# A change to a kernel

A Trainium2 kernel in raw Bass. Each change is traced through the code before it is run; then its result is given, and at the end why.

## The inputs

From the reference program:

~~~python
kernel_name = 'mk_xattn_ffn_d1_seqx_r8_ee8f6a'
~~~

The reference program's inputs, by name, type and shape:

~~~text
x: float32 [4, 256, 128]
ctx_1024: float32 [4, 256, 128]
L0_xattn_Wq: float32 [128, 128]
L0_xattn_bq: float32 [128]
L0_xattn_Wk: float32 [128, 128]
L0_xattn_bk: float32 [128]
L0_xattn_Wv: float32 [128, 128]
L0_xattn_bv: float32 [128]
L0_xattn_Er: float32 [256, 8]
L0_ffn_gate: float32 [128, 8]
L0_ffn_W1: float32 [8, 128, 256]
L0_ffn_b1: float32 [8, 256]
L0_ffn_W2: float32 [8, 256, 128]
L0_ffn_b2: float32 [8, 128]
~~~

## The kernel

This version passes the check below. Parts that the changes do not touch are left out, as marked.

~~~python
from contextlib import ExitStack
import numpy as np
import concourse.bass as bass
from concourse import mybir
F32 = mybir.dt.float32
BF16 = mybir.dt.bfloat16
ALU = mybir.AluOpType
ACT = mybir.ActivationFunctionType
AX = mybir.AxisListType
B, S, D, H, DH = 4, 256, 128, 16, 8
E, HID = 8, 256
P = 128
TILES = B * S // P
ROWS = 8
GROUPS = 4
BLOCK = ROWS * GROUPS
# ... lines 17 to 46 stand in the diff
LN_T, KV, Q, Q_T, ROWS_0, ROWS_1, ROWS_2, ROWS_3 = range(8)
VALUES_T, LN2_T, GATE, GATE_T = range(4)
VW = 32
def build(nc, t):
    ctx = ExitStack()
    with ctx:
        def sb(name, shape, dt=F32):
            return ctx.enter_context(nc.sbuf_tensor(name, shape, dt))
        def ps(name, shape, dt=F32):
            return ctx.enter_context(nc.psum_tensor(name, shape, dt))
        def sem(name):
            return ctx.enter_context(nc.semaphore(name))
        x_sb = sb("x_sb", [P, TILES, D])
        ctxT = sb("ctxT", [D, B * S])
# ... lines 61 to 80 stand in the diff
        b2_sb = sb("b2_sb", [E, D])
        gate_sb = sb("gate_sb", [D, E])
        stats = sb("stats", [P, TILES, 6])
        mean_var = sb("mean_var", [P, TILES, 2])
        var_eps = sb("var_eps", [P, TILES])
        rstd = sb("rstd", [P, TILES])
        minus_half = sb("minus_half", [P, TILES])
        xn = sb("xn", [P, TILES, D])
        xnT = sb("xnT", [D, S])
        kT = sb("kT", [D, B, S])
        v_one = sb("v_one", [P, TILES, H, VW])
# ... lines 92 to 98 stand in the diff
        probsT = sb("probsT", [P, 3, H, P])
        inv_sum = sb("inv_sum", [P, H])
        pv_sb = sb("pv_sb", [P, H // 4, P])
        attn = sb("attn", [P, H, DH])
        x1 = sb("x1", [P, TILES, D])
        stats2 = sb("stats2", [P, 6])
        mean_var2 = sb("mean_var2", [P, 2])
# ... lines 106 to 112 stand in the diff
        gate_exp = sb("gate_exp", [P, E])
        gate_sum = sb("gate_sum", [P, 1])
        diff = sb("diff", [P, E, E])
        above = sb("above", [P, E, E])
        rank = sb("rank", [P, E])
        picked = sb("picked", [P, E])
        picked_sum = sb("picked_sum", [P, 1])
# ... lines 120 to 144 stand in the diff
        prep_done = sem("prep_done")
        prep_copied = sem("prep_copied")
        rows_copied = sem("rows_copied")
# ... lines 148 to 152 left out
        exp_done = sem("exp_done")
        turned = sem("turned")
        turned_copied = sem("turned_copied")
# ... lines 156 to 161 left out
        bias2_done = sem("bias2_done")
        bias2_added = sem("bias2_added")
        tile_done = sem("tile_done")
        tile_copied = sem("tile_copied")
        top_ready = sem("top_ready")
        gate_exp_ready = sem("gate_exp_ready")
        gates_ready = sem("gates_ready")
        h_done = sem("h_done")
        relu_done = sem("relu_done")
        expert_done = sem("expert_done")
        added = sem("added")
        dve_chain = sem("dve_chain")
# ... lines 174 to 212 stand in the diff
                    pool.wait_ge(prep_copied, 4 * (u // 2) + Q + 1)
                if u >= 2:
                    pool.wait_ge(prep_done, 8 * (u // 2 - 1) + (ROWS_1 if s == 0 else ROWS_3) + 1)
                pool.tensor_tensor(
                    q_expand[:, s, :, :].rearrange("p h (r d) -> p h r d", r=ROWS),
                    q_sb[:, s, :].rearrange("p (h d) -> p h d", h=H).unsqueeze(2).to_broadcast([P, H, ROWS, DH]),
                    row_mask.unsqueeze(1).unsqueeze(3).to_broadcast([P, H, ROWS, DH]),
                    ALU.mult).then_inc(expanded, 1)
            def heads1(b):
                pool.wait_ge(prep_copied, 4 * b + Q_T + 1)
                pool.tensor_tensor(
                    q_heads[:, b % 2, 1, :, :, :],
                    qT[:, 1, :].rearrange("p (g r) -> p g r", r=ROWS).unsqueeze(2).to_broadcast([P, P // ROWS, H, ROWS]),
                    head_mask.unsqueeze(1).unsqueeze(3).to_broadcast([P, P // ROWS, H, ROWS]),
                    ALU.mult).then_inc(heads1_ready, 1)
# ... lines 228 to 237 stand in the diff
                    expand(2 * b + 3)
                power(2 * b)
                if b + 1 < B:
                    heads1(b + 1)
                power(2 * b + 1)
        @block.tensor
        def _(pe):
# ... lines 245 to 270 stand in the diff
                        mm = pe.transpose(prep_ps[:, s * P:(s + 1) * P], q_sb[:, s, :], ident)
                else:
                    i = step - ROWS_0
                    s = i // 2
                    if i == 0:
                        pe.wait_ge(prep_copied, 4 * b + 4)
                    else:
                        pe.wait_ge(rows_copied, 4 * b + i)
                    pe.wait_ge(expanded, 2 * b + s + 1)
                    for j in range(4):
                        h = 8 * (i % 2) + 2 * j
                        pair = q_expand[:, s, h:h + 2, :].rearrange("p h c -> p (h c)")
                        mm = pe.transpose(prep_ps[:, j * P:(j + 1) * P], pair, ident)
                mm.then_inc(prep_done, 1)
            def scores(n):
                b, k = divmod(n, PER_BATCH)
                s = k // PER_TILE
                if k % PER_TILE == 0:
                    pe.wait_ge(rows_copied, 4 * b + 2 * s + 2)
                    if s == 0:
                        pe.wait_ge(heads0_ready, b + 1)
# ... lines 292 to 317 stand in the diff
                for c, key0, keys in units_of(n):
                    unit = UNITS_BEFORE[n] + c
                    if unit >= 2:
                        pe.wait_ge(turned_copied, unit - 1)
                    for g in range(GROUPS):
                        mm = pe.transpose(pt[unit % 2][0:keys, g * P:(g + 1) * P],
                                          probs[:, n % 3, g, key0:key0 + keys], ident)
                    mm.then_inc(turned, 1)
            def values(u):
                b, s = divmod(u, 2)
# ... lines 328 to 335 stand in the diff
                        for q in range(4):
                            mm = pe.matmul(tile_ps[VW * q:VW * (q + 1), P * m:P * (m + 1)],
                                           v_one[:, 2 * b + c, 4 * m + q, :], probsT[:, s + c, 4 * m + q, :],
                                           start=(c == 0), stop=(c == s), tile_position=(0, VW * q))
                mm.then_inc(pv_done, 1)
            def tile(u, step):
                if step == VALUES_T:
                    pe.wait_ge(pv_copied, u + 1)
                    for m in range(H // 4):
                        mm = pe.transpose(tile_ps[:, P * m:P * (m + 1)], pv_sb[:, m, :], ident)
                elif step == LN2_T:
                    pe.wait_ge(pv_used, u + 1)
                    pe.wait_ge(xn2_ready, u + 1)
                    mm = pe.transpose(tile_ps[:, 0:P], xn2[:, :], ident)
# ... lines 350 to 431 stand in the diff
                    act.wait_ge(turned, UNITS_BEFORE[n - 2])
                keys = BLOCK * (n % PER_BATCH + 1)
                for g in range(GROUPS):
                    last = act.activation(probs[:, n % 3, g, 0:keys], sc[n % 2][:, g, 0:keys], ACT.Exp,
                                          bias=neg_max[:, n % 4, g:g + 1])
                last.then_inc(exp_done, 1)
            def values_out(u):
                act.wait_ge(pv_done, u + 1)
                act.activation(pv_sb[:, :, :].rearrange("p m n -> p (m n)"), tile_ps[:, :], ACT.Copy
                               ).then_inc(pv_copied, 1)
            def gate_exponents(u):
# ... lines 443 to 475 stand in the diff
            def link(ins):
                chain[0] += 1
                ins.then_inc(dve_chain, 1)
                dve.wait_ge(dve_chain, chain[0])
            def prep_out(b, step):
                dve.wait_ge(prep_done, 8 * b + step + 1)
                if step == LN_T:
# ... lines 483 to 494 stand in the diff
                    dve.tensor_copy(qT[:, :, :].rearrange("p s n -> p (s n)"), prep_ps[:, 0:S]
                                    ).then_inc(prep_copied, 1)
            def heads0(b):
                dve.wait_ge(prep_copied, 4 * b + 4)
                dve.tensor_tensor(
                    q_heads[:, b % 2, 0, :, :, :],
                    qT[:, 0, :].rearrange("p (g r) -> p g r", r=ROWS).unsqueeze(2).to_broadcast([P, P // ROWS, H, ROWS]),
                    head_mask.unsqueeze(1).unsqueeze(3).to_broadcast([P, P // ROWS, H, ROWS]),
                    ALU.mult).then_inc(heads0_ready, 1)
            def maxima(n):
                dve.wait_ge(scores_done, n + 1)
                keys = BLOCK * (n % PER_BATCH + 1)
                dve.tensor_reduce(neg_max[:, n % 4, :], sc[n % 2][:, :, 0:keys], AX.X, ALU.max,
                                  negate=True).then_inc(max_ready, 1)
            def turned_out(n):
                k = n % PER_BATCH
                q0 = BLOCK * (k % PER_TILE)
# ... lines 512 to 517 stand in the diff
                                    ).then_inc(turned_copied, 1)
            def residual(u):
                dve.wait_ge(tile_done, 4 * u + VALUES_T + 1)
                pv = tile_ps[:, :].rearrange("p (h c) -> p h c", h=H)
                link(dve.reciprocal(inv_sum[:, :], pv[:, :, DH]))
                dve.tensor_tensor(attn[:, :, :], pv[:, :, 0:DH],
                                  inv_sum[:, :].unsqueeze(2).to_broadcast([P, H, DH]), ALU.mult).then_inc(pv_used, 1)
# ... lines 525 to 529 left out
                dve.tensor_scalar(var_eps2[:, :], mean_var2[:, 1:2], EPS, None, ALU.add).then_inc(var2_ready, 1)
            def norm2(u):
                dve.wait_ge(rstd2_ready, u + 1)
                if u:
                    dve.wait_ge(tile_done, 4 * (u - 1) + LN2_T + 1)
                dve.tensor_scalar(xn2[:, :], x1[:, u, :], mean_var2[:, 0:1], rstd2[:, 0:1], ALU.subtract,
                                  ALU.mult).then_inc(xn2_ready, 1)
            def tile_out(u, step):
                dve.wait_ge(tile_done, 4 * u + step + 1)
# ... lines 539 to 556 stand in the diff
                link(dve.scalar_tensor_tensor(out=above[:, :, :], in0=diff[:, :, :], scalar=-1.0, in1=tie_tri,
                                              op0=ALU.mult, op1=ALU.is_lt))
                link(dve.tensor_reduce(rank[:, :], above[:, :, :], AX.X, ALU.add))
                dve.wait_ge(gate_exp_ready, u + 1)
                link(dve.scalar_tensor_tensor(out=picked[:, :], in0=rank[:, :], scalar=2.0, in1=gate_exp[:, :],
                                              op0=ALU.is_lt, op1=ALU.mult, accum_out=picked_sum[:, :]))
# ... lines 563 to 635 stand in the diff
    from concourse.bass_utils import run_bass_kernel_spmd
    a = lambda v: np.ascontiguousarray(np.asarray(v))
    arrays = {
        "x": a(x),
        "ctxT": a(np.asarray(ctx_1024).reshape(B * S, D).T),
# ... lines 641 to 661 left out
~~~

## The check

Each version is built for the chip and then run in the instruction-level simulator with its race detector on. The run must end, and the outputs must be finite and agree with the reference within bounds. A version can fail by a data race, a semaphore race, a deadlock, NaN or inf, wrong values, a read of memory that it has not written, or a refusal by the build. The simulator fills memory that was never written with NaN and refuses most reads of bytes that still belong to an earlier tile.

## Change 1, to the kernel above

~~~diff
--- before.py
+++ after.py
@@ -17,30 +17,28 @@
 BLOCKS = B * S // BLOCK
 PER_BATCH = S // BLOCK
 PER_TILE = P // BLOCK
-PAIRS = 2
-BLOCKS_PAIR = BLOCKS // PAIRS
-TILES_PAIR = TILES // PAIRS
 CHUNKS = 2 * E
+K_ROWS = ROWS * DH + ROWS
+ER_W = S + BLOCK
 MASKED = -1e30
 EPS = 1e-5
 SCALE = float(DH) ** -0.5
 TIE = 1.2e-38
-HT_BUFS = 6
+HT_BUFS = 3
 def shape_constants():
     part = np.arange(P)
     row_mask = (part[:, None] % ROWS == np.arange(ROWS)).astype(np.float32)
     head_mask = (part[:, None] // DH == np.arange(H)).astype(np.float32)
-    col_row = np.tile(np.arange(ROWS), H)
-    mask_rows = (np.arange(ROWS)[:, None] == col_row).astype(np.float32)
-    mask_keys = np.where(np.arange(BLOCK)[None, :] > np.arange(ROWS)[:, None], MASKED, 0.0).astype(np.float32)
+    mask_rows = (np.arange(ROWS)[:, None] == np.tile(np.arange(ROWS), H)).astype(np.float32)
+    mask_er = np.where(np.arange(ER_W)[None, :] - np.arange(ROWS)[:, None] >= S, MASKED, 0.0).astype(np.float32)
     i, j = np.meshgrid(np.arange(E), np.arange(E), indexing="ij")
     tie = np.broadcast_to(np.where(j < i, TIE, 0.0).astype(np.float32).reshape(1, E * E), (P, E * E))
     wide = np.concatenate([np.eye(P, dtype=np.float32), row_mask, head_mask, tie], axis=1)
-    return {"const_wide": np.ascontiguousarray(wide),
-            "const_mask": np.ascontiguousarray(np.concatenate([mask_rows, mask_keys], axis=1))}
+    return {"const_wide": np.ascontiguousarray(wide), "const_rows": mask_rows, "const_er": mask_er}
 def units_of(n):
     keys = BLOCK * (n % PER_BATCH + 1)
     return [(c, c * P, min(P, keys - c * P)) for c in range((keys + P - 1) // P)]
+FFN_AFTER = [8 * b + 13 for b in range(B - 2)]
 UNITS_BEFORE = [0]
 for _n in range(BLOCKS):
     UNITS_BEFORE.append(UNITS_BEFORE[-1] + len(units_of(_n)))
@@ -61,20 +59,16 @@
         wqT = sb("wqT", [D, D])
         wkT = sb("wkT", [D, D])
         wvT = sb("wvT", [D, D])
-        bq_row = sb("bq_row", [1, D])
-        bv_row = sb("bv_row", [1, D])
+        bq_all = sb("bq_all", [P, D])
+        bq_scaled = sb("bq_scaled", [P, D])
+        bv_all = sb("bv_all", [P, D])
         bk_col = sb("bk_col", [D, 1])
-        ones_row = sb("ones_row", [1, P])
-        er_shift = sb("er_shift", [ROWS * DH, S + ROWS])
+        er_shift = sb("er_shift", [K_ROWS, ER_W])
         wide = sb("wide", [P, P + ROWS + H + E * E])
         ident = wide[:, 0:P]
         row_mask = wide[:, P:P + ROWS]
         head_mask = wide[:, P + ROWS:P + ROWS + H]
         tie_tri = wide[:, P + ROWS + H:].rearrange("p (i j) -> p i j", i=E)
-        mask_f32 = sb("mask_f32", [ROWS, P + BLOCK])
-        mask_b16 = sb("mask_b16", [ROWS, P + BLOCK], BF16)
-        mask_rows = mask_b16[:, 0:P]
-        mask_keys = mask_b16[:, P:P + BLOCK]
         w1 = sb("w1", [D, E, HID])
         w2 = sb("w2", [P, CHUNKS, D])
         b1_col = sb("b1_col", [P, CHUNKS])
@@ -92,7 +86,7 @@
         q_sb = sb("q_sb", [P, 2, D])
         qT = sb("qT", [D, 2, P])
         q_expand = sb("q_expand", [P, 2, H, ROWS * DH])
-        q_rows = sb("q_rows", [ROWS * DH, 2, 2, P // ROWS, H, ROWS])
+        q_rows = sb("q_rows", [K_ROWS, 2, 2, P // ROWS, H, ROWS])
         q_heads = sb("q_heads", [D, 2, 2, P // ROWS, H, ROWS])
         neg_max = sb("neg_max", [P, 4, GROUPS])
         probs = sb("probs", [P, 3, GROUPS, S])
@@ -106,7 +100,7 @@
         var_eps2 = sb("var_eps2", [P, 1])
         rstd2 = sb("rstd2", [P, 1])
         xn2 = sb("xn2", [P, D])
-        xn2T = sb("xn2T", [D, TILES_PAIR, P])
+        xn2T = sb("xn2T", [D, 4, P])
         logits = sb("logits", [P, E])
         sorted8 = sb("sorted8", [P, E])
         neg_top = sb("neg_top", [P, 1])
@@ -120,25 +114,28 @@
         inv_gate_sum = sb("inv_gate_sum", [P, 1])
         denom = sb("denom", [P, 1])
         inv_denom = sb("inv_denom", [P, 1])
-        gates = sb("gates", [P, TILES_PAIR, E])
-        gatesT = sb("gatesT", [E, TILES_PAIR, P])
-        hT = sb("hT", [P, HT_BUFS, TILES_PAIR * P])
+        gates = sb("gates", [P, 4, E])
+        gatesT = sb("gatesT", [E, 4, P])
+        hT = sb("hT", [P, HT_BUFS, 2, S])
         sc = [ps(f"sc{i}", [P, GROUPS, S]) for i in range(2)]
         pt = [ps(f"pt{i}", [P, GROUPS * P]) for i in range(2)]
         tile_ps = ps("tile_ps", [P, 512])
         prep_ps = ps("prep_ps", [P, 512])
-        h_ps = [sc[0][:, 2 * i:2 * i + 2, :].rearrange("p a b -> p (a b)") for i in range(2)]
-        o_ps = [sc[1][:, 2 * i:2 * i + 2, :].rearrange("p a (c d) -> p (a c) d", d=D) for i in range(2)]
+        h_ps = [sc[0][:, 2 * i:2 * i + 2, :] for i in range(2)]
+        o_ps = [sc[1][:, 2 * i, :].rearrange("p (s d) -> p s d", d=D) for i in range(2)]
         x_loaded = sem("x_loaded")
+        rest_loaded = sem("rest_loaded")
         const_loaded = sem("const_loaded")
         er_loaded = sem("er_loaded")
+        mask_loaded = sem("mask_loaded")
         wq_loaded = sem("wq_loaded")
         kv_loaded = sem("kv_loaded")
+        bias_loaded = sem("bias_loaded")
         ffn_loaded = sem("ffn_loaded")
         stored = sem("stored")
         er_zeroed = sem("er_zeroed")
         filled = sem("filled")
-        mask_ready = sem("mask_ready")
+        bq_ready = sem("bq_ready")
         var_ready = sem("var_ready")
         rstd_ready = sem("rstd_ready")
         xn_ready = sem("xn_ready")
@@ -174,39 +171,34 @@
         block = ctx.enter_context(nc.Block())
         @block.sync
         def _(sp):
-            sp.dma_start(x_sb[:, :, :], t["x"].rearrange("b (s p) d -> p (b s) d", p=P)).then_inc(x_loaded, 16)
+            x_in = t["x"].rearrange("b (s p) d -> p (b s) d", p=P)
+            out = t["out"].rearrange("b (s p) d -> p (b s) d", p=P)
+            sp.dma_start(x_sb[:, 0:2, :], x_in[:, 0:2, :]).then_inc(x_loaded, 16)
             sp.dma_start(wqT[:, :], t["wqT"]).then_inc(wq_loaded, 16)
-            sp.dma_start(bq_row[:, :], t["bq"]).then_inc(wq_loaded, 16)
             sp.dma_start(ctxT[:, :], t["ctxT"]).then_inc(kv_loaded, 16)
-            sp.dma_start(wkT[:, :], t["wkT"]).then_inc(kv_loaded, 16)
-            sp.dma_start(wvT[:, :], t["wvT"]).then_inc(kv_loaded, 16)
-            sp.dma_start(bk_col[:, :], t["bk"]).then_inc(kv_loaded, 16)
-            sp.dma_start(bv_row[:, :], t["bv"]).then_inc(kv_loaded, 16)
+            sp.dma_start(x_sb[:, 2:TILES, :], x_in[:, 2:TILES, :]).then_inc(rest_loaded, 16)
             sp.wait_ge(er_zeroed, 1)
             for r in range(ROWS):
                 sp.dma_start(er_shift[DH * r:DH * (r + 1), r:r + S], t["erT"]).then_inc(er_loaded, 16)
+            sp.dma_start(er_shift[ROWS * DH:K_ROWS, :], t["const_er"]).then_inc(er_loaded, 16)
             sp.dma_start(w1[:, :, :], t["w1"].rearrange("e d h -> d e h")).then_inc(ffn_loaded, 16)
             sp.dma_start(w2[:, :, :], t["w2"].rearrange("e (c p) d -> p (e c) d", p=P)).then_inc(ffn_loaded, 16)
             sp.dma_start(b1_col[:, :], t["b1T"]).then_inc(ffn_loaded, 16)
             sp.dma_start(b2_sb[:, :], t["b2"]).then_inc(ffn_loaded, 16)
             sp.dma_start(gate_sb[:, :], t["gate"]).then_inc(ffn_loaded, 16)
-            out = t["out"].rearrange("b (s p) d -> p (b s) d", p=P)
-            for pair in range(PAIRS):
-                sp.wait_ge(added, E * (pair + 1))
-                u0 = TILES_PAIR * pair
-                sp.dma_start(out[:, u0:u0 + TILES_PAIR, :], x1[:, u0:u0 + TILES_PAIR, :]).then_inc(stored, 16)
-            sp.wait_ge(stored, 16 * PAIRS)
+            for b in range(B):
+                sp.wait_ge(added, E * (b + 1))
+                sp.dma_start(out[:, 2 * b:2 * b + 2, :], x1[:, 2 * b:2 * b + 2, :]).then_inc(stored, 16)
+            sp.wait_ge(stored, 16 * B)
         @block.gpsimd
         def _(pool):
             pool.memset(er_shift[:, :], 0.0).then_inc(er_zeroed, 1)
             pool.memset(minus_half[:, :], -0.5).then_inc(filled, 1)
-            pool.memset(ones_row[:, :], 1.0).then_inc(filled, 1)
+            pool.wait_ge(filled, 1)
+            pool.wait_ge(var_ready, 1)
+            pool.tensor_tensor(rstd[:, 0:2], var_eps[:, 0:2], minus_half[:, 0:2], ALU.pow).then_inc(rstd_ready, 1)
             pool.memset(v_one[:, :, :, DH:DH + 1], 1.0).then_inc(filled, 1)
             pool.memset(v_one[:, :, :, DH + 1:VW], 0.0).then_inc(filled, 1)
-            pool.memset(probsT[:, :, :, :], 0.0).then_inc(filled, 1)
-            pool.wait_ge(filled, 1)
-            pool.wait_ge(var_ready, 1)
-            pool.tensor_tensor(rstd[:, :], var_eps[:, :], minus_half[:, :], ALU.pow).then_inc(rstd_ready, 1)
             def expand(u):
                 s = u % 2
                 if s == 0:
@@ -228,10 +220,15 @@
             def power(u):
                 pool.wait_ge(var2_ready, u + 1)
                 pool.tensor_tensor(rstd2[:, :], var_eps2[:, :], minus_half[:, 0:1], ALU.pow).then_inc(rstd2_ready, 1)
-            pool.wait_ge(const_loaded, 32)
+            pool.wait_ge(const_loaded, 16)
             expand(0)
             expand(1)
+            pool.wait_ge(var_ready, 2)
+            pool.tensor_tensor(rstd[:, 2:TILES], var_eps[:, 2:TILES], minus_half[:, 2:TILES], ALU.pow
+                               ).then_inc(rstd_ready, 1)
             heads1(0)
+            pool.memset(probsT[:, 0, :, :], 0.0).then_inc(filled, 1)
+            pool.memset(probsT[:, 2, :, :], 0.0).then_inc(filled, 1)
             for b in range(B):
                 if b + 1 < B:
                     expand(2 * b + 2)
@@ -245,26 +242,25 @@
             def prep(b, step):
                 base = 8 * b
                 if step == LN_T:
-                    pe.wait_ge(xn_ready, TILES)
+                    pe.wait_ge(xn_ready, 2 * b + 2)
                     if b > 0:
                         pe.wait_ge(rows_copied, 4 * b)
                     for s in range(2):
                         mm = pe.transpose(prep_ps[:, s * P:(s + 1) * P], xn[:, 2 * b + s, :], ident)
                 elif step == KV:
                     pe.wait_ge(prep_copied, 4 * b + KV)
-                    pe.wait_ge(kv_loaded, 80)
+                    pe.wait_ge(kv_loaded, 48)
                     pe.matmul(prep_ps[:, 0:S], wkT[:, :], ctxT[:, b * S:(b + 1) * S], start=True, stop=True)
                     for s in range(2):
                         out = prep_ps[:, S + s * P:S + (s + 1) * P]
-                        pe.matmul(out, ctxT[:, b * S + s * P:b * S + (s + 1) * P], wvT[:, :], start=True, stop=False)
-                        mm = pe.matmul(out, ones_row[:, :], bv_row[:, :], start=False, stop=True)
+                        mm = pe.matmul(out, ctxT[:, b * S + s * P:b * S + (s + 1) * P], wvT[:, :],
+                                       start=True, stop=True)
                 elif step == Q:
                     pe.wait_ge(prep_copied, 4 * b + Q)
-                    pe.wait_ge(wq_loaded, 32)
+                    pe.wait_ge(wq_loaded, 16)
                     for s in range(2):
                         out = prep_ps[:, s * P:(s + 1) * P]
-                        pe.matmul(out, xnT[:, s * P:(s + 1) * P], wqT[:, :], start=True, stop=False)
-                        mm = pe.matmul(out, ones_row[:, :], bq_row[:, :], start=False, stop=True)
+                        mm = pe.matmul(out, xnT[:, s * P:(s + 1) * P], wqT[:, :], start=True, stop=True)
                 elif step == Q_T:
                     pe.wait_ge(prep_copied, 4 * b + Q_T)
                     for s in range(2):
@@ -292,26 +288,26 @@
                     else:
                         pe.wait_ge(heads1_ready, b + 1)
                 if n == 0:
-                    pe.wait_ge(er_loaded, 16 * ROWS)
-                    pe.wait_ge(mask_ready, 1)
+                    pe.wait_ge(er_loaded, 16 * (ROWS + 1))
+                    pe.wait_ge(mask_loaded, 16)
                 if n >= 2:
                     pe.wait_ge(exp_done, n - 1)
-                if n % BLOCKS_PAIR == 0 and n:
-                    pair = n // BLOCKS_PAIR
-                    pe.wait_ge(relu_done, CHUNKS * pair)
-                    pe.wait_ge(added, E * pair)
+                if n > FFN_AFTER[0]:
+                    ffns = sum(n > at for at in FFN_AFTER)
+                    pe.wait_ge(relu_done, E * ffns)
+                    pe.wait_ge(added, E * ffns)
                 keys = BLOCK * (k + 1)
                 for g in range(GROUPS):
                     row0 = BLOCK * k + ROWS * g
                     seen = row0 + ROWS
                     group = (row0 - P * s) // ROWS
-                    pe.matmul(sc[n % 2][:, g, 0:seen], q_rows[:, b % 2, s, group, :, :].rearrange("p h r -> p (h r)"),
-                              er_shift[:, S - 1 - row0:S - 1 - row0 + seen],
+                    pe.matmul(sc[n % 2][:, g, 0:keys],
+                              q_rows[:, b % 2, s, group, :, :].rearrange("p h r -> p (h r)"),
+                              er_shift[:, S - 1 - row0:S - 1 - row0 + keys],
                               start=True, stop=False, skip_group_check=True)
-                    pe.matmul(sc[n % 2][:, g, 0:seen], q_heads[:, b % 2, s, group, :, :].rearrange("p h r -> p (h r)"),
-                              kT[:, b, 0:seen], start=False, stop=False, skip_group_check=True)
-                    mm = pe.matmul(sc[n % 2][:, g, row0:keys], mask_rows, mask_keys[:, 0:keys - row0],
-                                   start=False, stop=True, skip_group_check=True)
+                    mm = pe.matmul(sc[n % 2][:, g, 0:seen],
+                                   q_heads[:, b % 2, s, group, :, :].rearrange("p h r -> p (h r)"),
+                                   kT[:, b, 0:seen], start=False, stop=True, skip_group_check=True)
                 mm.then_inc(scores_done, 1)
             def turn(n):
                 pe.wait_ge(exp_done, n + 1)
@@ -328,8 +324,8 @@
                 pe.wait_ge(turned_copied, UNITS_BEFORE[PER_TILE * (u + 1)])
                 if u:
                     pe.wait_ge(tile_copied, 3 * u)
-                if u % TILES_PAIR == 0 and u:
-                    pe.wait_ge(bias2_added, u // TILES_PAIR)
+                if u == 0:
+                    pe.wait_ge(filled, 5)
                 pe.wait_ge(prep_copied, 4 * b + KV + 1)
                 for m in range(H // 4):
                     for c in range(s + 1):
@@ -350,82 +346,115 @@
                 elif step == GATE:
                     pe.wait_ge(tile_copied, 3 * u + 1)
                     pe.wait_ge(ffn_loaded, 80)
-                    mm = pe.matmul(tile_ps[:, 0:E], xn2T[:, u % TILES_PAIR, :], gate_sb[:, :], start=True, stop=True)
+                    mm = pe.matmul(tile_ps[:, 0:E], xn2T[:, u % 4, :], gate_sb[:, :], start=True, stop=True)
                 else:
                     pe.wait_ge(tile_copied, 3 * u + 2)
                     pe.wait_ge(gates_ready, u + 1)
-                    mm = pe.transpose(tile_ps[0:E, 0:P], gates[:, u % TILES_PAIR, :], ident)
+                    mm = pe.transpose(tile_ps[0:E, 0:P], gates[:, u % 4, :], ident)
                 mm.then_inc(tile_done, 1)
-            def bias2(pair):
-                pe.wait_ge(tile_copied, 3 * TILES_PAIR * (pair + 1))
-                for tt in range(TILES_PAIR):
-                    mm = pe.matmul(tile_ps[:, D * tt:D * (tt + 1)], gatesT[:, tt, :], b2_sb[:, :],
+            def bias2(b):
+                pe.wait_ge(tile_copied, 3 * (2 * b + 2))
+                pe.wait_ge(added, E * b)
+                for s in range(2):
+                    mm = pe.matmul(o_ps[1][:, s, :], gatesT[:, (2 * b + s) % 4, :], b2_sb[:, :],
                                    start=True, stop=True)
                 mm.then_inc(bias2_done, 1)
-            def hidden(pair, c):
-                i = CHUNKS * pair + c
+            def hidden(b, e):
+                i = E * b + e
+                if e == 0:
+                    pe.wait_ge(tile_copied, 3 * (2 * b + 1) + 1)
                 if i >= 2:
                     pe.wait_ge(relu_done, i - 1)
-                mm = pe.matmul(h_ps[c % 2], w1[:, c // 2, P * (c % 2):P * (c % 2 + 1)],
-                               xn2T[:, :, :].rearrange("p t n -> p (t n)"), start=True, stop=True)
+                tok = xn2T[:, (2 * b) % 4:(2 * b) % 4 + 2, :].rearrange("p t n -> p (t n)")
+                for c in range(2):
+                    mm = pe.matmul(h_ps[i % 2][:, c, :], w1[:, e, P * c:P * (c + 1)], tok, start=True, stop=True)
                 mm.then_inc(h_done, 1)
-            def experts(pair, e):
-                i = E * pair + e
-                pe.wait_ge(relu_done, CHUNKS * pair + 2 * e + 2)
+            def expert(b, e):
+                i = E * b + e
+                pe.wait_ge(relu_done, i + 1)
+                if e == 0:
+                    pe.wait_ge(exp_done, min(FFN_AFTER[b] + 1 if b < len(FFN_AFTER) else BLOCKS, BLOCKS))
+                if e == 1:
+                    pe.wait_ge(bias2_added, b + 1)
                 if i >= 2:
                     pe.wait_ge(added, i - 1)
-                for tt in range(TILES_PAIR):
+                for s in range(2):
                     for c in range(2):
-                        mm = pe.matmul(o_ps[e % 2][:, tt, :],
-                                       hT[:, (2 * e + c) % HT_BUFS, tt * P:(tt + 1) * P],
+                        mm = pe.matmul(o_ps[i % 2][:, s, :], hT[:, i % HT_BUFS, c, s * P:(s + 1) * P],
                                        w2[:, 2 * e + c, :], start=(c == 0), stop=(c == 1))
                 mm.then_inc(expert_done, 1)
-            pe.wait_ge(const_loaded, 32)
-            pe.wait_ge(filled, 5)
+            def ffn(b):
+                hidden(b, 0)
+                hidden(b, 1)
+                expert(b, 0)
+                bias2(b)
+                for e in range(1, E):
+                    if e + 1 < E:
+                        hidden(b, e + 1)
+                    expert(b, e)
+            pe.wait_ge(const_loaded, 16)
             for step in range(8):
                 prep(0, step)
-            for pair in range(PAIRS):
-                first = BLOCKS_PAIR * pair
-                for n in range(first, first + BLOCKS_PAIR):
-                    scores(n)
-                    if n // PER_BATCH + 1 < B:
-                        prep(n // PER_BATCH + 1, n % PER_BATCH)
-                    u, step = divmod(n - 5, PER_TILE)
-                    if u >= TILES_PAIR * pair:
-                        tile(u, step)
-                    if n > first:
-                        turn(n - 1)
-                        if n % PER_TILE == 0:
-                            values(n // PER_TILE - 1)
-                last = TILES_PAIR * (pair + 1) - 1
-                turn(first + BLOCKS_PAIR - 1)
-                tile(last - 1, GATE_T)
-                values(last)
-                tile(last, VALUES_T)
-                tile(last, LN2_T)
-                tile(last, GATE)
-                hidden(pair, 0)
-                hidden(pair, 1)
-                tile(last, GATE_T)
-                hidden(pair, 2)
-                bias2(pair)
-                hidden(pair, 3)
-                for e in range(E):
-                    experts(pair, e)
-                    if e + 2 < E:
-                        hidden(pair, 2 * e + 4)
-                        hidden(pair, 2 * e + 5)
+            for n in range(BLOCKS):
+                scores(n)
+                if n // PER_BATCH + 1 < B:
+                    prep(n // PER_BATCH + 1, n % PER_BATCH)
+                u, at = divmod(n - 5, PER_TILE)
+                if at == 0 and u > 0:
+                    tile(u - 1, GATE_T)
+                if at > 0 and u >= 0:
+                    tile(u, at - 1)
+                if n:
+                    turn(n - 1)
+                if at == 0 and u >= 0:
+                    values(u)
+                if n in FFN_AFTER:
+                    ffn(FFN_AFTER.index(n))
+            b = B - 2
+            u = TILES - 2
+            turn(BLOCKS - 1)
+            tile(u, GATE)
+            hidden(b, 0)
+            hidden(b, 1)
+            tile(u, GATE_T)
+            expert(b, 0)
+            bias2(b)
+            hidden(b, 2)
+            values(u + 1)
+            expert(b, 1)
+            for e, step in ((3, VALUES_T), (4, LN2_T), (5, GATE), (6, GATE_T)):
+                hidden(b, e)
+                tile(u + 1, step)
+                expert(b, e - 1)
+            hidden(b, 7)
+            expert(b, 6)
+            hidden(b + 1, 0)
+            expert(b, 7)
+            hidden(b + 1, 1)
+            expert(b + 1, 0)
+            bias2(b + 1)
+            for e in range(1, E):
+                if e + 1 < E:
+                    hidden(b + 1, e + 1)
+                expert(b + 1, e)
         @block.scalar
         def _(act):
             act.dma_start(wide[:, :], t["const_wide"]).then_inc(const_loaded, 16)
-            act.dma_start(mask_f32[:, :], t["const_mask"]).then_inc(const_loaded, 16)
+            act.dma_start(wkT[:, :], t["wkT"]).then_inc(kv_loaded, 16)
+            act.dma_start(wvT[:, :], t["wvT"]).then_inc(kv_loaded, 16)
+            act.dma_start(bq_all[:, :], t["bq"].partition_broadcast(P)).then_inc(bias_loaded, 16)
+            act.dma_start(bv_all[:, :], t["bv"].partition_broadcast(P)).then_inc(bias_loaded, 16)
+            act.dma_start(bk_col[:, :], t["bk"]).then_inc(bias_loaded, 16)
+            act.dma_start(q_rows[ROWS * DH:K_ROWS, :, :, :, :, :].rearrange("p a s g h r -> p (a s g) (h r)"),
+                          t["const_rows"].unsqueeze(1).to_broadcast([ROWS, 4 * P // ROWS, P])
+                          ).then_inc(mask_loaded, 16)
             def rows_out(b, i):
                 act.wait_ge(prep_done, 8 * b + ROWS_0 + i + 1)
                 s, h0 = i // 2, 8 * (i % 2)
                 src = prep_ps[:, :].rearrange("p (j g r) -> p j g r", j=4, r=ROWS)
                 dst = q_rows[:, b % 2, s, :, h0:h0 + 8, :].rearrange("p g (j o) r -> p o j g r", o=2)
-                act.activation(dst[:, 0, :, :, :], src[0:64, :, :, :], ACT.Copy)
-                act.activation(dst[:, 1, :, :, :], src[64:128, :, :, :], ACT.Copy).then_inc(rows_copied, 1)
+                act.activation(dst[0:64, 0, :, :, :], src[0:64, :, :, :], ACT.Copy)
+                act.activation(dst[0:64, 1, :, :, :], src[64:128, :, :, :], ACT.Copy).then_inc(rows_copied, 1)
             def exponents(n):
                 act.wait_ge(max_ready, n + 1)
                 if n >= 3:
@@ -443,33 +472,44 @@
                 act.wait_ge(top_ready, u + 1)
                 act.activation(gate_exp[:, :], logits[:, :], ACT.Exp, bias=neg_top[:, :],
                                accum_out=gate_sum[:, :]).then_inc(gate_exp_ready, 1)
-            def relu(pair, c):
-                i = CHUNKS * pair + c
+            def relu(b, e):
+                i = E * b + e
                 act.wait_ge(h_done, i + 1)
                 if i >= HT_BUFS:
-                    act.wait_ge(expert_done, (i - HT_BUFS) // 2 + 1)
+                    act.wait_ge(expert_done, i - HT_BUFS + 1)
                 if i == 0:
                     act.wait_ge(ffn_loaded, 80)
-                act.activation(hT[:, c % HT_BUFS, :], h_ps[c % 2], ACT.Relu,
-                               bias=b1_col[:, c:c + 1]).then_inc(relu_done, 1)
+                for c in range(2):
+                    last = act.activation(hT[:, i % HT_BUFS, c, :], h_ps[i % 2][:, c, :], ACT.Relu,
+                                          bias=b1_col[:, 2 * e + c:2 * e + c + 1])
+                last.then_inc(relu_done, 1)
             for i in range(4):
                 rows_out(0, i)
-            for pair in range(PAIRS):
-                first = BLOCKS_PAIR * pair
-                for n in range(first, first + BLOCKS_PAIR):
-                    if n % PER_TILE == 1 and n > first + 1:
-                        values_out(n // PER_TILE - 1)
-                    exponents(n)
-                    b, k = divmod(n, PER_BATCH)
-                    if b + 1 < B and k >= ROWS_0:
-                        rows_out(b + 1, k - ROWS_0)
-                    u, step = divmod(n - 5, PER_TILE)
-                    if step == GATE and u >= TILES_PAIR * pair:
-                        gate_exponents(u)
-                values_out(TILES_PAIR * (pair + 1) - 1)
-                gate_exponents(TILES_PAIR * (pair + 1) - 1)
-                for c in range(CHUNKS):
-                    relu(pair, c)
+            for n in range(BLOCKS):
+                u, at = divmod(n - 5, PER_TILE)
+                if at == 1 and u >= 0:
+                    values_out(u)
+                exponents(n)
+                b, k = divmod(n, PER_BATCH)
+                if b + 1 < B and k >= ROWS_0:
+                    rows_out(b + 1, k - ROWS_0)
+                if at == 1 + GATE and u >= 0:
+                    gate_exponents(u)
+                if n in FFN_AFTER:
+                    for e in range(E):
+                        relu(FFN_AFTER.index(n), e)
+            b = B - 2
+            gate_exponents(TILES - 2)
+            for e in range(3):
+                relu(b, e)
+            values_out(TILES - 1)
+            for e in range(3, 6):
+                relu(b, e)
+            gate_exponents(TILES - 1)
+            for e in range(6, E):
+                relu(b, e)
+            for e in range(E):
+                relu(b + 1, e)
         @block.vector
         def _(dve):
             chain = [0]
@@ -483,12 +523,14 @@
                     dve.tensor_copy(xnT[:, :], prep_ps[:, 0:S]).then_inc(prep_copied, 1)
                 elif step == KV:
                     dve.tensor_scalar(kT[:, b, :], prep_ps[:, 0:S], bk_col[:, 0:1], None, ALU.add)
-                    dve.tensor_copy(v_one[:, 2 * b:2 * b + 2, :, 0:DH],
-                                    prep_ps[:, S:2 * S].rearrange("p (s h d) -> p s h d", s=2, h=H)
-                                    ).then_inc(prep_copied, 1)
+                    bv = bv_all[:, :].rearrange("p (h d) -> p h d", h=H).unsqueeze(1).to_broadcast([P, 2, H, DH])
+                    dve.tensor_tensor(v_one[:, 2 * b:2 * b + 2, :, 0:DH],
+                                      prep_ps[:, S:2 * S].rearrange("p (s h d) -> p s h d", s=2, h=H),
+                                      bv, ALU.add).then_inc(prep_copied, 1)
                 elif step == Q:
-                    dve.tensor_scalar(q_sb[:, :, :].rearrange("p s d -> p (s d)"), prep_ps[:, 0:S], SCALE, None,
-                                      ALU.mult).then_inc(prep_copied, 1)
+                    dve.scalar_tensor_tensor(out=q_sb[:, :, :], in0=prep_ps[:, 0:S].rearrange("p (s d) -> p s d", s=2),
+                                             scalar=SCALE, in1=bq_scaled[:, :].unsqueeze(1).to_broadcast([P, 2, D]),
+                                             op0=ALU.mult, op1=ALU.add).then_inc(prep_copied, 1)
                 elif step == Q_T:
                     if b:
                         dve.wait_ge(heads1_ready, b)
@@ -512,6 +554,8 @@
                 for c, key0, keys in units_of(n):
                     unit = UNITS_BEFORE[n] + c
                     dve.wait_ge(turned, unit + 1)
+                    if n == 0:
+                        dve.wait_ge(filled, 5)
                     dst = probsT[0:keys, k // PER_TILE + c, :, q0:q0 + BLOCK]
                     dve.tensor_copy(dst.rearrange("p h (g r) -> p g h r", g=GROUPS),
                                     pt[unit % 2][0:keys, :].rearrange("p (g h r) -> p g h r", g=GROUPS, h=H)
@@ -539,18 +583,19 @@
                 if step == VALUES_T:
                     residual(u)
                 elif step == LN2_T:
-                    dve.tensor_copy(xn2T[:, u % TILES_PAIR, :], tile_ps[:, 0:P]).then_inc(tile_copied, 1)
+                    dve.tensor_copy(xn2T[:, u % 4, :], tile_ps[:, 0:P]).then_inc(tile_copied, 1)
                 elif step == GATE:
                     dve.tensor_copy(logits[:, :], tile_ps[:, 0:E]).then_inc(tile_copied, 1)
                     dve.wait_ge(tile_copied, 3 * u + 2)
                     link(dve.max(sorted8[:, :], logits[:, :]))
                     dve.tensor_scalar(neg_top[:, :], sorted8[:, 0:1], -1.0, None, ALU.mult).then_inc(top_ready, 1)
                 else:
-                    dve.tensor_copy(gatesT[:, u % TILES_PAIR, :], tile_ps[0:E, 0:P]).then_inc(tile_copied, 1)
-            def add_bias2(pair):
-                dve.wait_ge(bias2_done, pair + 1)
-                x1_pair = x1[:, TILES_PAIR * pair:TILES_PAIR * (pair + 1), :].rearrange("p t d -> p (t d)")
-                dve.tensor_tensor(x1_pair, tile_ps[:, :], x1_pair, ALU.add).then_inc(bias2_added, 1)
+                    dve.tensor_copy(gatesT[:, u % 4, :], tile_ps[0:E, 0:P]).then_inc(tile_copied, 1)
+            def add_bias2(b):
+                dve.wait_ge(bias2_done, b + 1)
+                dve.wait_ge(added, E * b + 1)
+                dve.tensor_tensor(x1[:, 2 * b:2 * b + 2, :], o_ps[1], x1[:, 2 * b:2 * b + 2, :], ALU.add
+                                  ).then_inc(bias2_added, 1)
             def pick(u):
                 link(dve.tensor_tensor(diff[:, :, :], logits[:, :].unsqueeze(1).to_broadcast([P, E, E]),
                                        logits[:, :].unsqueeze(2).to_broadcast([P, E, E]), ALU.subtract))
@@ -563,73 +608,102 @@
                 link(dve.reciprocal(inv_gate_sum[:, :], gate_sum[:, :]))
                 link(dve.tensor_scalar(denom[:, :], picked_sum[:, :], inv_gate_sum[:, 0:1], 1e-12, ALU.mult, ALU.max))
                 link(dve.reciprocal(inv_denom[:, :], denom[:, :]))
-                dve.tensor_scalar(gates[:, u % TILES_PAIR, :], picked[:, :], inv_gate_sum[:, 0:1],
+                dve.tensor_scalar(gates[:, u % 4, :], picked[:, :], inv_gate_sum[:, 0:1],
                                   inv_denom[:, 0:1], ALU.mult, ALU.mult).then_inc(gates_ready, 1)
-            def add_expert(pair, e):
-                i = E * pair + e
+            def add_expert(b, e):
+                i = E * b + e
                 dve.wait_ge(expert_done, i + 1)
-                if e:
+                if e == 0:
+                    dve.wait_ge(gates_ready, 2 * b + 2)
+                elif e == 1:
+                    dve.wait_ge(bias2_added, b + 1)
+                else:
                     dve.wait_ge(added, i)
-                else:
-                    dve.wait_ge(bias2_added, pair + 1)
-                for tt in range(TILES_PAIR):
-                    u = TILES_PAIR * pair + tt
-                    last = dve.scalar_tensor_tensor(out=x1[:, u, :], in0=o_ps[e % 2][:, tt, :],
-                                                    scalar=gates[:, tt, e:e + 1], in1=x1[:, u, :],
+                for s in range(2):
+                    u = 2 * b + s
+                    last = dve.scalar_tensor_tensor(out=x1[:, u, :], in0=o_ps[i % 2][:, s, :],
+                                                    scalar=gates[:, u % 4, e:e + 1], in1=x1[:, u, :],
                                                     op0=ALU.mult, op1=ALU.add)
                 last.then_inc(added, 1)
+            def variances(u0, u1):
+                for u in range(u0, u1):
+                    ins = dve.bn_stats(stats[:, u, :], x_sb[:, u, :])
+                link(ins)
+                for u in range(u0, u1):
+                    ins = dve.bn_aggr(mean_var[:, u, :], stats[:, u, :])
+                link(ins)
+                dve.tensor_scalar(var_eps[:, u0:u1], mean_var[:, u0:u1, 1], EPS, None, ALU.add
+                                  ).then_inc(var_ready, 1)
+            def norm1(u0, u1):
+                for u in range(u0, u1):
+                    dve.tensor_scalar(xn[:, u, :], x_sb[:, u, :], mean_var[:, u, 0:1], rstd[:, u:u + 1],
+                                      ALU.subtract, ALU.mult).then_inc(xn_ready, 1)
             dve.wait_ge(x_loaded, 16)
-            for u in range(TILES):
-                ins = dve.bn_stats(stats[:, u, :], x_sb[:, u, :])
-            link(ins)
-            for u in range(TILES):
-                ins = dve.bn_aggr(mean_var[:, u, :], stats[:, u, :])
-            link(ins)
-            dve.tensor_scalar(var_eps[:, :], mean_var[:, :, 1], EPS, None, ALU.add).then_inc(var_ready, 1)
-            dve.wait_ge(const_loaded, 32)
-            dve.tensor_copy(mask_b16[:, :], mask_f32[:, :]).then_inc(mask_ready, 1)
+            variances(0, 2)
             dve.wait_ge(rstd_ready, 1)
-            for u in range(TILES):
-                dve.tensor_scalar(xn[:, u, :], x_sb[:, u, :], mean_var[:, u, 0:1], rstd[:, u:u + 1], ALU.subtract,
-                                  ALU.mult).then_inc(xn_ready, 1)
-            dve.wait_ge(kv_loaded, 80)
-            dve.wait_ge(filled, 5)
-            for step in range(4):
-                prep_out(0, step)
+            norm1(0, 2)
+            prep_out(0, LN_T)
+            dve.wait_ge(bias_loaded, 48)
+            dve.tensor_scalar(bq_scaled[:, :], bq_all[:, :], SCALE, None, ALU.mult).then_inc(bq_ready, 1)
+            prep_out(0, KV)
+            dve.wait_ge(bq_ready, 1)
+            prep_out(0, Q)
+            prep_out(0, Q_T)
+            dve.wait_ge(rest_loaded, 16)
+            variances(2, TILES)
+            dve.wait_ge(const_loaded, 16)
             heads0(0)
-            for pair in range(PAIRS):
-                first = BLOCKS_PAIR * pair
-                for n in range(first, first + BLOCKS_PAIR):
-                    b, k = divmod(n, PER_BATCH)
-                    u, step = divmod(n - 5, PER_TILE)
-                    if u < TILES_PAIR * pair:
-                        step = None
-                    if step == LN2_T:
-                        norm2(u)
-                    if step == GATE_T:
-                        pick(u)
-                    maxima(n)
-                    if b + 1 < B and k < 4:
-                        prep_out(b + 1, k)
-                    if b + 1 < B and k == 5:
-                        heads0(b + 1)
-                    if step is not None:
-                        tile_out(u, step)
-                    if n > first:
-                        turned_out(n - 1)
-                last = TILES_PAIR * (pair + 1) - 1
-                turned_out(first + BLOCKS_PAIR - 1)
-                pick(last - 1)
-                tile_out(last - 1, GATE_T)
-                tile_out(last, VALUES_T)
-                norm2(last)
-                tile_out(last, LN2_T)
-                tile_out(last, GATE)
-                pick(last)
-                tile_out(last, GATE_T)
-                add_bias2(pair)
-                for e in range(E):
-                    add_expert(pair, e)
+            dve.wait_ge(rstd_ready, 2)
+            norm1(2, TILES)
+            for n in range(BLOCKS):
+                b, k = divmod(n, PER_BATCH)
+                u, at = divmod(n - 5, PER_TILE)
+                if at == 1 + LN2_T and u >= 0:
+                    norm2(u)
+                if at == 0 and u > 0:
+                    pick(u - 1)
+                maxima(n)
+                if b + 1 < B and k < 4:
+                    prep_out(b + 1, k)
+                if b + 1 < B and k == 5:
+                    heads0(b + 1)
+                if at == 0 and u > 0:
+                    tile_out(u - 1, GATE_T)
+                if at > 0 and u >= 0:
+                    tile_out(u, at - 1)
+                if n:
+                    turned_out(n - 1)
+                if n in FFN_AFTER:
+                    b = FFN_AFTER.index(n)
+                    add_expert(b, 0)
+                    add_bias2(b)
+                    for e in range(1, E):
+                        add_expert(b, e)
+            b = B - 2
+            u = TILES - 2
+            turned_out(BLOCKS - 1)
+            tile_out(u, GATE)
+            pick(u)
+            tile_out(u, GATE_T)
+            add_expert(b, 0)
+            add_bias2(b)
+            add_expert(b, 1)
+            tile_out(u + 1, VALUES_T)
+            norm2(u + 1)
+            add_expert(b, 2)
+            tile_out(u + 1, LN2_T)
+            add_expert(b, 3)
+            tile_out(u + 1, GATE)
+            add_expert(b, 4)
+            pick(u + 1)
+            tile_out(u + 1, GATE_T)
+            add_expert(b, 5)
+            add_expert(b, 6)
+            add_expert(b, 7)
+            add_expert(b + 1, 0)
+            add_bias2(b + 1)
+            for e in range(1, E):
+                add_expert(b + 1, e)
 def kernel(x, ctx_1024, L0_xattn_Wq, L0_xattn_bq, L0_xattn_Wk, L0_xattn_bk, L0_xattn_Wv, L0_xattn_bv,
            L0_xattn_Er, L0_ffn_gate, L0_ffn_W1, L0_ffn_b1, L0_ffn_W2, L0_ffn_b2):
     import concourse.bacc as bacc
~~~

### Trace

1. Hunks in order.
- Constants: pair names leave; K_ROWS = 72, ER_W = 288, HT_BUFS = 3, FFN_AFTER = [13, 21]. `const_mask` becomes `const_rows` and `const_er`.
- SBUF: bias rows become [P, D] tiles. `er_shift` is [72, 288] and `q_rows` has 72 partitions. `xn2T`, `gates`, `gatesT` keep four slots and `hT` is [P, 3, 2, 256].
- PSUM views: `h_ps[i]` is bank i of `sc[0]`; `o_ps[i]` is the first half of bank i of `sc[1]`.
- Semaphores: `rest_loaded`, `mask_loaded`, `bias_loaded`, `bq_ready` are new.
- SP: split x load, mask rows, one store per batch. Pool: split `pow`, reordered memsets, no memset of probsT slot 1.
- PE, ACT, DVE: two matmuls per score group, FFN per batch, tile steps one block later, new tail.

2. Space. `hT` falls from 12 KiB to 6 KiB; the bias tiles take about 1.5 KiB. PSUM stays at 2+2+1+1+1+1 = 8 banks.

3. Does the mask in the contraction give the same scores? Column j = key + 255 - row0. `mask_er` is -1e30 where j - r >= 256, which is key > row0 + r. The slice ends at 255 - row0 + keys = 287 - 8g, inside 288. The first matmul covers 0:keys with start; the second adds on 0:seen before the next g starts. A later start in that bank clears bits, not data. In seen:keys every row is masked.

4. Who writes partitions 64..71? `er_shift[64:72, :]` is loaded after `er_zeroed`, and PE waits `er_loaded` 16*9 = 144, exactly nine DMAs. The q_rows DMA is [8, 64, 128] on both sides (2*2*16 = 64) and sets `mask_loaded` 16. `rows_out` now writes `dst[0:64, ...]`, disjoint.

5. Loads. `kv_loaded`: ctxT, wkT, wvT = 48, waited 48. `bias_loaded`: bq, bv, bk = 48, waited 48. `wq_loaded` and `const_loaded` each have one DMA. All are full totals. `t["bq"].partition_broadcast(P)` may meet a [1, D] tensor, since it formerly filled a [1, D] tile. The declaration is left out, as are the unchanged lines that hand the constants over, so neither is a finding.

6. Start-up. DVE: var_ready 1. Pool: `filled` 1, pow on 0:2, rstd_ready 1. DVE makes xn 0 and 1; PE needs xn_ready 2. DVE proceeds through Q_T (prep_copied 4), then variances(2, 8), var_ready 2. Pool's expand(0) needs prep_copied 3, then it waits var_ready 2 and sets rstd_ready 2. DVE waits for that only after heads0(0). PE's ROWS steps wait for Pool's expands and ACT's copies, none of which needs DVE's second norm. No cycle. `bq_ready` orders bq_scaled, and ps*SCALE + bq*SCALE equals the old value.

7. `filled`. DVE now writes v_one columns 0:8 without waiting for Pool's memsets of 8:9 and 9:32. Is that a race? The elements are disjoint. PE reads all 32 only after `pe.wait_ge(filled, 5)` and prep_copied. Count: minus_half, two on v_one, two on probsT = 5. Pool's own wait for 1 precedes the other increments.

8. Is probsT slot 1 read unwritten? It is used only for s = 1, c = 0. For k = 4..7, keys >= 160, so c = 0 has 128 keys and four q0 blocks fill the slot. Slots 0 and 2 are partial and zeroed, and turned_out(0) waits `filled` 5. Closed.

9. Tile schedule. values(0) is at n = 5, VALUES_T at 6, LN2_T at 7, GATE at 8, GATE_T at 9. DVE: norm2(0) at 7, pick(0) at 9. ACT: values_out(0) at 6, gate_exponents(0) at 8. values(1) at n = 9 needs tile_copied 3, given by tile_out(0, GATE_T) at n = 9, before turned_out(8). Pool power(1) is met at n = 10, before PE needs expanded 5 at n = 12. power(2) is met at n = 14 and heads1(2) follows, ahead of the n = 19 wait.

10. ffn(0) after n = 13. hidden(0, 0) overwrites `sc[0]`: turn(12) has waited exp_done 13, and ACT's exponents waited max_ready, so both readers are finished. expert(0, 0) waits exp_done 14 for `sc[1]`. bias2 needs tile_copied 6, met by GATE_T of tile 1 at n = 13. add_expert 0, add_bias2 (added 1), add_expert 1 (bias2_added 1) form a chain on x1. expert 1 waits bias2_added before reusing `o_ps[1]`. scores(14) waits relu_done 8 and added 8; scores(22) waits 16 of each.

11. Slots. relu(3) waits expert_done 1, so hT slot 0 is free; relu(8) waits 6. hidden(i) waits relu_done i-1 and expert(i) waits added i-1: both cover user i-2. Tile 4 reuses slot 0 of xn2T at n = 23, after ffn(0). In the tail tiles 6 and 7 use slots 2, 3 while batch 2 uses 0, 1. Different banks are used by concurrent PE writes and readers.

12. Tail. Main loop ends with tile(6, LN2_T). ACT: gate_exponents(6), relu 16..18, values_out(7). PE: GATE, hidden 16, 17, GATE_T, expert 16, bias2(2) with tile_copied 18, hidden 18, values(7) with tile_copied 21, expert 17. tile(7, VALUES_T) needs pv_copied 8, after relu 18, whose h_done 19 is already issued. tile(7, GATE_T) needs pick(7), which follows add_expert 20. expert 20 precedes that transpose and needs only added 19 and relu_done 21. gate_exponents(7) follows relu 21, whose hidden 21 is earlier. hidden(3, 0) needs tile_copied 22, met. bias2(3) needs 24 and added 24, both earlier on DVE. No cycle.

13. Stores: added 8(b+1) includes both tiles and the bias; `stored` 64. Operands: the v_one add has one PSUM input and three free dimensions, as the head products have.

14. Forecast: the riskiest new access is the FFN's reuse of sc between blocks, closed by turn(12)'s exp_done 13, expert's exp_done 14 and the scores waits on relu_done and added. The remaining doubt is the bias broadcast shape. A pass is expected.

Verdict before the run: it passes the check (chance of passing: 80 in 100).

### Result

The version passed the check.

## Why change 1 passed

A near version failed with a data race:

~~~text
RaceCondition: Single-core race (core 0)
WRITE(probsT) without proper synchronization with prior op WRITE(probsT) which is Pool instruction #15, but this WRITE is only synchronized with Pool instructions through #13.
Prior Instruction I-97 :  PL Memset out=[dt.float32@probsT_set:[[6144, 128], [1, 2048]]] mode=Const constant=0  update:S[filled]++1
Current Instruction I-2013 : DVE TensorCopy wait:S[turned]>=1 out=[dt.float32@probsT_set:[[6144, 32], [8, 4], [128, 16], [1, 8]]] in=[dt.float32@pt0_set:[[512, 32], [1, 512]]]  update:S[turned_copied]++1
~~~

From that version to this one:

~~~diff
--- before.py
+++ after.py
@@ -555,4 +555,6 @@
                     unit = UNITS_BEFORE[n] + c
                     dve.wait_ge(turned, unit + 1)
+                    if n == 0:
+                        dve.wait_ge(filled, 5)
                     dst = probsT[0:keys, k // PER_TILE + c, :, q0:q0 + BLOCK]
                     dve.tensor_copy(dst.rearrange("p h (g r) -> p g h r", g=GROUPS),
~~~

The easiest place to break was the zeroing of `probsT`. The passing kernel cleared it early on Pool, and before its block loop DVE ran `dve.wait_ge(filled, 5)`. The change removes that wait and moves the memsets of slots 0 and 2 behind `heads1(0)`, so DVE's first transposed copy into slot 0 could run beside Pool's memset of the same bytes.

The line that orders them is `dve.wait_ge(filled, 5)` under `if n == 0:` in `turned_out`. `filled` has exactly five increments (`minus_half`, two on `v_one`, two on `probsT`), so 5 means that all have completed. Later copies follow on DVE, and slot 2 is first written at n = 4. The wait cannot deadlock: Pool's `heads1(0)` needs `prep_copied` 4 and the second `pow` needs `var_ready` 2, both produced earlier on DVE.

The near version lacks only that line. Its message names Pool's memset of 2048 elements at the start of `probsT` against a DVE TensorCopy to the same tensor that waits only for `turned`. `turned` carries no knowledge of the late memset. PE's own `pe.wait_ge(filled, 5)` stands in `values(0)`, at n = 5, too late for `turned_out(0)`.

The rule comes from the message and the code: two engines writing the same bytes need a semaphore order.

On a chip. No chip run of this version is shown, and a pass in the simulator leaves that open.

The trace in hindsight. The forecast was right. Step 8 decided it: slots 0 and 2 are zeroed, "turned_out(0) waits `filled` 5", and step 7 counted that 5 correctly. Step 14 named the reuse of `sc` as the riskiest access; its recounted values hold (`exp_done` 13 and 14, `relu_done` and `added` 8), while the near version broke at the place step 8 closed. Step 5 left the shape of `t["bq"]` and the handing over of the constants open, as they rest on left-out lines; the pass settles that they build and give values within bounds.

To carry over. When a buffer's initial memset is moved later and an early wait is removed, find the first writer of the same bytes on another engine as well as the first reader, and check that each is ordered after every memset of those bytes, as by a wait that counts their increments.
